# A change to a kernel

A Trainium2 kernel in Tile for eight cores. Each change is traced through the code before it is run; then its result is given, and at the end why.

## The inputs

From the reference program:

~~~python
kernel_name = 'mk_adj_preln_d2_adj_r2_7d0e90'
~~~

The reference program's inputs, by name, type and shape, before any split over the cores:

~~~text
x: bfloat16 [16, 512, 128]
adj: bfloat16 [512, 512]
L0_gnn_alpha_train: bfloat16 [512]
L0_gnn_w: bfloat16 [128, 128]
L0_gnn_d: bfloat16 [128]
L0_gnn_fc_in_w: bfloat16 [128, 128]
L0_gnn_fc_in_b: bfloat16 [128]
L1_gnn_Wc: bfloat16 [128, 128]
L1_gnn_bc: bfloat16 [128]
L1_gnn_g1: bfloat16 [128]
L1_gnn_be1: bfloat16 [128]
L1_gnn_Wq: bfloat16 [128, 128]
L1_gnn_Wk: bfloat16 [128, 128]
L1_gnn_Wv: bfloat16 [128, 128]
L1_gnn_Wo: bfloat16 [128, 128]
L1_gnn_bo: bfloat16 [128]
L1_gnn_g2: bfloat16 [128]
L1_gnn_be2: bfloat16 [128]
L1_gnn_W1: bfloat16 [128, 256]
L1_gnn_b1: bfloat16 [256]
L1_gnn_W2: bfloat16 [256, 128]
L1_gnn_b2: bfloat16 [128]
L1_gnn_g3: bfloat16 [128]
L1_gnn_be3: bfloat16 [128]
~~~

## The kernel

This version passes the check below.

~~~python
import contextlib
from math import comb
import concourse.bass as bass
from concourse import mybir
from concourse.replica_groups import get_cc_xor_peer_info
BF = mybir.dt.bfloat16
F = mybir.dt.float32
ALU = mybir.AluOpType
ACTF = mybir.ActivationFunctionType
AX = mybir.AxisListType
DT = 0.125
EPS = 1e-5
NEG = -30000.0
N_EIG = 6
def input_shard_spec():
    return {"x": (("core_a", "core_b", "hbm"), None, None)}
def kernel(tc, ins, outs):
    nc = tc.nc
    I = {k.replace("L0_gnn_", "a_").replace("L1_gnn_", ""): v for k, v in ins.items()}
    x_d, adj_d, out = I["x"], I["adj"], outs[0]
    V, S, G, P, SP = nc.vector, nc.scalar, nc.gpsimd, nc.tensor, nc.sync
    with (
        tc.sbuf_pool(name="cst", bufs=1) as cst,
        tc.sbuf_pool(name="wk", bufs=2) as wk,
        tc.psum_pool(name="ps", bufs=2) as ps,
        tc.psum_pool(name="pacc", bufs=1) as pacc,
        contextlib.ExitStack() as phase,
    ):
        phase.enter_context(tc.block(schedule_with_timeline_sim=True))
        def T(shape, dt=BF, name=None):
            return cst.tile(shape, dt, name=name)
        def W(shape, dt=BF, name=None, bufs=2):
            return wk.tile(shape, dt, name=name, bufs=bufs)
        def PS(shape, dt=F, tag="m"):
            return ps.tile(shape, dt, name=tag, tag=tag)
        def PX(shape, dt=F, tag="po"):
            return pacc.tile(shape, dt, name=tag, tag=tag)
        S.preload_act_table_set("natural_log_exp_and_others")
        pid = nc.partition_id()
        hi, lo2 = pid // 2, (pid % 2) * 2
        idn = T([128, 128], name="idn")
        G.memset(idn[:], 1.0)
        G.affine_select(out=idn[:], in_=idn[:], compare_op=ALU.is_equal, fill=0.0, base=0,
                        pattern=[[-1, 128]], channel_multiplier=1)
        xs = T([128, 2, 4, 128], name="xs")
        A = T([128, 4, 512], name="A")
        xv = x_d[:, :, :].rearrange("b (p t) d -> p b t d", t=4)
        av = adj_d[:, :].rearrange("(p t) m -> p t m", t=4)
        ac = T([128, 4], name="ac")
        w0 = T([128, 128], name="w0")
        colb = T([128, 10], name="colb")
        Wf = T([128, 128], name="Wf")
        def col(ap, i, n=1, eng=None):
            (eng or SP).dma_start(out=colb[:, i:i + n], in_=ap.rearrange("(k p) -> p k", p=128))
        SP.dma_start(out=A[:, 0:2], in_=av[:, 0:2])
        S.dma_start(out=A[:, 2:4], in_=av[:, 2:4])
        SP.dma_start(out=ac[:], in_=I["a_alpha_train"][:].rearrange("(p t) -> p t", t=4))
        S.dma_start(out=w0[:], in_=I["a_w"][:, :])
        col(I["a_d"][:], 0, eng=S)
        SP.dma_start(out=xs[:, 0], in_=xv[:, 0])
        SP.dma_start(out=xs[:, 1], in_=xv[:, 1])
        SP.dma_start(out=Wf[:], in_=I["a_fc_in_w"][:, :])
        col(I["a_fc_in_b"][:], 1)
        col(I["g1"][:], 2)
        col(I["be1"][:], 3)
        Wm = {}
        for n in ("Wc", "Wk", "Wq", "Wv", "Wo"):
            Wm[n] = T([128, 128], name=n)
            SP.dma_start(out=Wm[n][:], in_=I[n][:, :])
        rowt = T([128, 128], name="rowt")
        G.memset(rowt[:], 0.0)
        bro = T([128, 2, 128], name="bro")
        G.memset(bro[:], 0.0)
        col(I["g2"][:], 4)
        col(I["be2"][:], 5)
        col(I["b1"][:], 6, 2)
        SP.dma_start(out=bro[0:1, 0], in_=I["bc"][:].unsqueeze(0))
        SP.dma_start(out=bro[0:1, 1], in_=I["bo"][:].unsqueeze(0))
        SP.dma_start(out=rowt[0:1], in_=I["b2"][:].unsqueeze(0))
        SP.dma_start(out=rowt[1:2], in_=I["be2"][:].unsqueeze(0))
        W1 = T([128, 256], name="W1")
        SP.dma_start(out=W1[:], in_=I["W1"][:, :])
        W2 = T([128, 2, 128], name="W2")
        SP.dma_start(out=W2[:], in_=I["W2"][:, :].rearrange("(k p) d -> p k d", p=128))
        g3 = T([128, 128], name="g3")
        be3 = T([128, 128], name="be3")
        colf = T([128, 10], F, name="colf")
        warm = T([128, 512], name="warm")
        V.memset(warm[:], 0.0)
        nsel = T([128, 4, 128], name="nsel")
        V.memset(nsel[:], 0.0)
        ones = T([128, 128], name="ones")
        V.memset(ones[:], 1.0)
        epst = T([128, 1], F, name="epst")
        V.memset(epst[:], EPS)
        onef = T([128, 128], F, name="onef")
        V.memset(onef[:], 1.0)
        wps = PS([128, 512])
        for i in range(10):
            P.matmul(wps[:], lhsT=warm[:, 0:128], rhs=warm[:], start=True, stop=True)
        cc_ = T([128, 4], F, name="cc")
        V.tensor_scalar(cc_[:], ac[:], -1.0, 80.0, ALU.mult, ALU.min)
        S.activation(cc_[:], cc_[:], ACTF.Exp)
        V.tensor_scalar(cc_[:], cc_[:], 1.0, 2.0 / DT, ALU.add, ALU.mult)
        V.reciprocal(cc_[:], cc_[:])
        cch = T([128, 1], F, name="cch")
        V.tensor_copy(cch[:], cc_[:, bass.ds(hi, 1)])
        CIc = T([128, 128], name="CIc")
        V.tensor_scalar_mul(CIc[:], idn[:], cch[:, 0:1])
        nidn = T([128, 128], name="nidn")
        V.tensor_scalar_mul(nidn[:], idn[:], -1.0)
        V.tensor_copy(nsel[:, bass.ds(hi, 1), :], nidn[:].unsqueeze(1))
        CI = T([128, 4, 128], name="CI")
        for t in range(4):
            V.tensor_scalar_mul(CI[:, t], idn[:], cc_[:, t:t + 1])
        ccb = cc_[:].unsqueeze(2).to_broadcast([128, 4, 128])
        Av = A[:].rearrange("p t (q s) -> p t s q", s=4)
        Ah = T([128, 512], name="Ah")
        V.tensor_copy(Ah[:].unsqueeze(1), A[:, bass.ds(hi, 1), :])
        V.tensor_copy(colf[:, 0:1], colb[:, 0:1])
        dcl = T([128, 1], F, name="dcl")
        V.tensor_scalar(dcl[:], colf[:, 0:1], 0.0, 1.0, ALU.max, ALU.min)
        wp = PS([128, 128], BF)
        P.transpose(wp[:], w0[:], idn[:])
        wT = T([128, 128], name="wT")
        S.copy(wT[:], wp[:])
        wTd = T([128, 128], name="wTd")
        V.tensor_scalar(wTd[:], wT[:], dcl[:, 0:1], DT, ALU.mult, ALU.mult)
        R = T([128, 9, 128], name="R")
        G.tensor_copy(R[:, 0], idn[:])
        qp = PS([128, 128])
        P.matmul(qp[:], lhsT=wTd[:], rhs=wT[:], start=True, stop=True)
        V.scalar_tensor_tensor(R[:, 1], idn[:], 1.0 - DT, qp[:], ALU.mult, ALU.add)
        Ahv = Ah[:].rearrange("p (q s) -> p s q", s=4)
        p = PS([128, 4, 128], F, "s")
        for s in range(4):
            P.matmul(p[:, s], lhsT=Ahv[:, s], rhs=CIc[:], start=True, stop=False)
            P.matmul(p[:, s], lhsT=nsel[:, s], rhs=CIc[:], start=False, stop=True)
        for i in range(7):
            P.matmul(wps[:], lhsT=warm[:, 0:128], rhs=warm[:], start=True, stop=True)
        d_ = T([128, 4, 128], name="d1")
        V.tensor_tensor(d_[:], p[:], ccb, ALU.mult)
        P2g = T([128, 8, 2, 128], name="P2g")
        P3g = T([128, 8, 2, 128], name="P3g")
        hh = []
        for i in range(2):
            p = PS([128, 4, 128], F, "s")
            for m in range(4):
                for k in range(4):
                    P.matmul(p[:, m], lhsT=Av[:, k, m], rhs=d_[:, k], start=k == 0, stop=False)
                P.matmul(p[:, m], lhsT=nidn[:], rhs=d_[:, m], start=False, stop=True)
            h = T([128, 2, 128], name=f"Ph{i}")
            S.copy(h[:], p[:, bass.ds(lo2, 2), :])
            hh.append(h)
            if i == 0:
                d_ = T([128, 4, 128], name="d2")
                V.tensor_tensor(d_[:], p[:], ccb, ALU.mult)
        with tc.collective(replica_groups=[list(range(8))], shared_outs=[P2g[:], P3g[:]], sems=2) as cc:
            for i, (g, h) in enumerate(((P2g, hh[0]), (P3g, hh[1]))):
                cc.remote_dma_broadcast_einops(g[:].rearrange("p r s c -> p r (s c)"), h[:].rearrange("p s c -> p (s c)"),
                                               remote_sem=cc.sems[i], repeat="R p f -> S p R f")
            for i, g in enumerate((P2g, P3g)):
                cc.wait_inc(cc.sems[i], 16, acquire=[g[:]])
        def gt(g, s, n):
            return g[:, 2 * n + s // 2, s % 2]
        def gr(g, s):
            return g[:].rearrange("p (n h) s c -> p n h s c", h=2)[:, :, s // 2, s % 2]
        for a, lo, n in ((1, 1, 1), (2, 1, 2), (4, 1, 4)):
            p = PS([128, n, 128])
            P.matmul(p[:], lhsT=R[:, a], rhs=R[:, lo:lo + n], start=True, stop=True)
            V.tensor_copy(R[:, a + 1:a + 1 + n], p[:])
        AT = T([128, 4, 4, 128], name="AT")
        S2 = T([128, 4, 4, 128], name="S2")
        MB = T([128, 4, 512], name="MB")
        for s in range(4):
            p = PX([128, 4, 128], BF, "psm" if s % 2 else "po")
            for t in range(4):
                P.transpose(p[:, t], Av[:, t, s], idn[:])
            S.copy(AT[:, s], p[:])
            (V if s % 2 else G).tensor_tensor(S2[:, s], AT[:, s], Av[:, s], ALU.add)
        v = W([128, 4], name="v")
        V.memset(v[:], 1.0)
        irho = T([128, 1], F, name="irho")
        for it in range(N_EIG + 1):
            p = PX([128, 4])
            for j in range(4):
                for i in range(4):
                    P.matmul(p[:, j:j + 1], lhsT=S2[:, i, j], rhs=v[:, i:i + 1], start=i == 0, stop=i == 3)
            if it == N_EIG:
                break
            if it == 0:
                y = T([128, 4], F, name="y0")
                V.tensor_copy(y[:], p[:])
                tot = PX([128, 4])
                P.matmul(tot[:], lhsT=onef[:], rhs=y[:], start=True, stop=True)
                rt = T([128, 1], F, name="rtot")
                V.tensor_reduce(rt[:], tot[:], AX.X, ALU.add)
                V.tensor_scalar_mul(rt[:], rt[:], 1.0 / 512.0)
                V.reciprocal(irho[:], rt[:])
                p = y
            v = W([128, 4], name="v")
            V.tensor_scalar_mul(v[:], p[:], irho[:, 0:1])
        qd = T([128, 2, 4], F, name="qd")
        V.tensor_tensor(qd[:, 0], p[:], v[:], ALU.mult)
        V.tensor_tensor(qd[:, 1], v[:], v[:], ALU.mult)
        qs = T([128, 2], F, name="qs")
        V.tensor_reduce(qs[:], qd[:], AX.X, ALU.add)
        lp = PX([128, 2])
        P.matmul(lp[:], lhsT=onef[:], rhs=qs[:], start=True, stop=True)
        ld = T([128, 2], F, name="ld")
        V.tensor_copy(ld[:], lp[:])
        den = T([128, 1], F, name="den")
        V.scalar_tensor_tensor(den[:], ld[:, 1:2], 2e-8, ld[:, 0:1], ALU.mult, ALU.add)
        V.reciprocal(den[:], den[:])
        lam2 = T([128, 1], F, name="lam2")
        V.scalar_tensor_tensor(lam2[:], ld[:, 1:2], 4.0, den[:], ALU.mult, ALU.mult)
        def stats(src, mv, t0=0):
            st = W([128, 4, 6], F, name="st")
            for t in range(4):
                V.bn_stats(st[:, t], src[:, t])
            for t in range(4):
                V.bn_aggr(mv[:, t0 + t], st[:, t])
        def rstd_act(mv, n):
            ve = W([128, n], F, name=f"ve{n}")
            S.activation(ve[:], mv[:, :, 1], ACTF.Ln, bias=epst[:, 0:1])
            y = W([128, n], F, name=f"rs{n}", bufs=4)
            S.activation(y[:], ve[:], ACTF.Exp, scale=-0.5)
            return y
        def transpose4(src, tag):
            p = PS([128, 4, 128], BF, tag)
            for t in range(4):
                P.transpose(p[:, t], src[:, t], idn[:])
            return p
        mv8 = T([128, 8, 2], F, name="mv8")
        for b in range(2):
            stats(xs[:, b], mv8, 4 * b)
        rs8 = rstd_act(mv8, 8)
        nm8 = T([128, 4], F, name="nm8")
        V.scalar_tensor_tensor(nm8[:], mv8[:, 4:8, 0], -1.0, rs8[:, 4:8], ALU.mult, ALU.mult)
        x0 = []
        x0T = []
        for b in range(2):
            o = W([128, 4, 128], name="x0n")
            for t in range(4):
                j = 4 * b + t
                if b == 0:
                    V.tensor_scalar(o[:, t], xs[:, b, t], mv8[:, j, 0:1], rs8[:, j:j + 1], ALU.subtract, ALU.mult)
                else:
                    S.activation(o[:, t], xs[:, b, t], ACTF.Relu, scale=rs8[:, j:j + 1], bias=nm8[:, t:t + 1])
            if b == 0:
                V.tensor_scalar_max(o[:], o[:], 0.0)
            x0.append(o)
            tp = transpose4(o, "m")
            xt = W([128, 4, 128], name="x0T")
            (S.copy if b == 0 else V.tensor_copy)(xt[:], tp[:])
            x0T.append(xt)
        PT = T([128, 4, 4, 128], name="PT")
        for s2 in range(2):
            p = PS([128, 2, 4, 128], F, "s")
            for i in range(2):
                s = 2 * s2 + i
                for t in range(4):
                    P.matmul(p[:, i, t], lhsT=Av[:, t, s], rhs=CI[:, t], start=True, stop=t != s)
                    if t == s:
                        P.matmul(p[:, i, t], lhsT=nidn[:], rhs=CI[:, t], start=False, stop=True)
            S.copy(PT[:, 2 * s2:2 * s2 + 2], p[:])
        sid = {}
        for c in (1, 7):
            sid[c] = T([128, 128], name=f"sid{c}")
            V.tensor_scalar_mul(sid[c][:], idn[:], DT * c)
        sWf = {1: Wf}
        for c in (8, 28, 56, 70):
            sWf[c] = T([128, 128], name=f"sWf{c}")
            V.tensor_scalar_mul(sWf[c][:], Wf[:], float(c))
        UT = T([128, 4, 128], name="UT")
        Bm = T([128, 128], name="Bm")
        U = T([128, 4, 9], name="U")
        V.memset(U[:, :, 0], 1.0)
        V.tensor_copy(colf[:, 1:2], colb[:, 1:2])
        G.memset(UT[:], 0.0)
        G.memset(Bm[:], 0.0)
        bz = T([128, 9, 9], name="bz")
        G.memset(bz[:], 0.0)
        for j in range(9):
            G.tensor_scalar_mul(bz[:, j, j:j + 1], colf[:, 1:2], float(comb(8, j)))
        Gm = T([128, 9, 128], name="Gm")
        acc = T([128, 6, 128], F, name="acc")
        def acc_terms(k):
            for j in range(min(6, 8 - k)):
                c = DT * comb(j + k, j)
                if k == 0:
                    V.tensor_scalar_mul(acc[:, j], R[:, 0], c)
                else:
                    V.scalar_tensor_tensor(acc[:, j], R[:, k], c, acc[:, j], ALU.mult, ALU.add)
        for grp in ((6, 7, 8), (3, 4, 5), (0, 1, 2)):
            p = PS([128, 3, 128])
            for i, j in enumerate(grp):
                P.matmul(p[:, i], lhsT=sWf[comb(8, j)][:], rhs=R[:, 8 - j], start=True, stop=j > 7 or j < 6)
                for k in range(0, 8 - j if j >= 6 else 0):
                    P.matmul(p[:, i], lhsT=sid[comb(j + k, j)][:], rhs=R[:, k], start=False, stop=k == 7 - j)
            for k in range({6: 3, 3: 6, 0: 8}[grp[0]]):
                if k >= {6: 0, 3: 3, 0: 6}[grp[0]]:
                    acc_terms(k)
            if grp[0] >= 6:
                S.copy(Gm[:, grp[0]:grp[0] + 3], p[:])
            else:
                V.tensor_tensor(Gm[:, grp[0]:grp[0] + 3], p[:], acc[:, grp[0]:grp[0] + 3], ALU.add)
        def bias_chain():
            for j in range(2):
                p = PX([128, 4], F, "psm")
                for n in range(4):
                    for m in range(4):
                        P.matmul(p[:, n:n + 1], lhsT=PT[:, m, n], rhs=U[:, m, j:j + 1], start=m == 0, stop=m == 3)
                V.tensor_copy(U[:, :, j + 1], p[:])
            for j in range(2):
                p = PX([128, 4, 3], F, "psm")
                for n in range(4):
                    for m in range(4):
                        P.matmul(p[:, n], lhsT=gt(P3g, m, n), rhs=U[:, m, 3 * j:3 * j + 3], start=m == 0, stop=m == 3)
                V.tensor_copy(U[:, :, 3 * j + 3:3 * j + 6], p[:])
            p = PX([9, 4, 128], BF, "psm")
            for n in range(4):
                P.transpose(p[:, n], U[:, n], idn[:])
            V.tensor_copy(UT[0:9], p[:])
            p = PX([9, 128], F, "psm")
            for j in range(9):
                P.matmul(p[:], lhsT=bz[:, j], rhs=R[:, 8 - j], start=j == 0, stop=j == 8)
            V.tensor_copy(Bm[0:9], p[:])
        r = [None, None]
        xr = [None, None]
        VT = [[x0T[b]] for b in range(2)]
        TAG = ("s", "m")
        def baby(b, src, nm):
            p = PS([128, 4, 128], F, TAG[b])
            for s in range(4):
                P.matmul(p[:], lhsT=x0[b][:, s], rhs=src(s), start=s == 0, stop=s == 3)
            t_ = W([128, 4, 128], name=nm)
            S.copy(t_[:], p[:])
            VT[b].append(t_)
        def stage(b, i):
            p = PS([128, 4, 128], F, TAG[b])
            for t in range(4):
                for k in range(3):
                    P.matmul(p[:, t], lhsT=VT[b][k][:, t], rhs=Gm[:, 3 * i + k], start=k == 0, stop=i == 2 and k == 2)
                if i == 0:
                    P.matmul(p[:, t], lhsT=UT[:, t], rhs=Bm[:], start=False, stop=False)
                    P.matmul(p[:, t], lhsT=idn[:], rhs=xs[:, b, t], start=False, stop=False)
                if i < 2:
                    for s in range(4):
                        P.matmul(p[:, t], lhsT=gt(P3g, s, t), rhs=r[b][:, s], start=False, stop=s == 3)
            if i > 0:
                r[b] = W([128, 4, 128], name=f"r{b}")
                (V.tensor_copy if b else S.copy)(r[b][:], p[:])
            else:
                xr[b] = p
        def l0(b):
            baby(b, lambda s: PT[:, s], "V1T")
            baby(b, lambda s: gr(P2g, s), "V2T")
            if b == 0:
                bias_chain()
            stage(b, 2)
            stage(b, 1)
            stage(b, 0)
        l0(0)
        V.tensor_copy(colf[:, 2:8], colb[:, 2:8])
        SP.dma_start(out=g3[:], in_=I["g3"][:].partition_broadcast(128))
        SP.dma_start(out=be3[:], in_=I["be3"][:].partition_broadcast(128))
        Cm = T([128, 128], name="Cm")
        V.tensor_scalar_add(Cm[:], idn[:], -1.0 / 128.0)
        onesD = T([128, 128], name="onesD")
        G.memset(onesD[:], 1.0 / 128.0)
        blk = T([128, 128], name="blk")
        G.memset(blk[:], 0.0)
        for h in range(4):
            G.memset(blk[32 * h:32 * h + 32, 32 * h:32 * h + 32], 1.0)
        zer = T([128, 128], name="zer")
        G.memset(zer[:], 0.0)
        idf = T([128, 128], F, name="idf")
        G.tensor_copy(idf[:], idn[:])
        self_ = T([128, 4, 128], F, name="self")
        G.memset(self_[:], 0.0)
        for h in range(4):
            G.memset(self_[32 * h:32 * h + 1, h], 1.0)
        pw = T([128, 1], F, name="pw")
        G.memset(pw[:], -0.5)
        eps3 = T([128, 1], F, name="eps3")
        V.memset(eps3[:], EPS)
        tiny = T([128, 1], F, name="tiny")
        V.memset(tiny[:], 1e-37)
        def centre(w_ap, nm, k=1):
            m = T([128, k], F, name=nm + "_m")
            V.tensor_reduce(m[:], w_ap, AX.X, ALU.add)
            V.tensor_scalar_mul(m[:], m[:], 1.0 / 128.0)
            o = T([128, k, 128], name=nm + "_c")
            for i in range(k):
                V.tensor_scalar(o[:, i], w_ap[:, i], m[:, i:i + 1], None, ALU.subtract)
            return o
        Wcc = centre(Wm["Wc"][:].unsqueeze(1), "Wc")
        Woc = centre(Wm["Wo"][:].unsqueeze(1), "Wo")
        W2c = centre(W2[:], "W2", 2)
        broc = centre(bro[:], "bro", 2)
        ones4 = T([128, 512], name="ones4")
        G.memset(ones4[:], 1.0)
        r2c = centre(rowt[:].unsqueeze(1), "rw")
        rows4 = T([128, 4, 128], name="rows4")
        G.tensor_copy(rows4[:], r2c[:].to_broadcast([128, 4, 128]))
        W1g = T([128, 256], name="W1g")
        V.tensor_scalar_mul(W1g[:], W1[:], colf[:, 4:5])
        D2 = T([128, 128], name="D2")
        V.tensor_scalar_mul(D2[:], Cm[:], colf[:, 4:5])
        rowsyg = T([128, 4, 128], name="rowsyg")
        D2yg = T([128, 2, 128], name="D2yg")
        W2yg = T([128, 2, 2, 128], name="W2yg")
        G.tensor_copy(D2yg[:, 0], D2[:])
        G.tensor_tensor(D2yg[:, 1], D2[:], g3[:], ALU.mult)
        for k in range(2):
            G.tensor_copy(rowsyg[:, 2 * k], rows4[:, 0])
            G.tensor_tensor(rowsyg[:, 2 * k + 1], rows4[:, 0], g3[:], ALU.mult)
            G.tensor_copy(W2yg[:, k, 0], W2c[:, k])
            G.tensor_tensor(W2yg[:, k, 1], W2c[:, k], g3[:], ALU.mult)
        bvec = T([128, 2], F, name="bvec")
        p = PX([128, 2], F, "psm")
        for k in range(2):
            P.matmul(p[:, k:k + 1], lhsT=W1[:, k * 128:(k + 1) * 128], rhs=colb[:, 5:6], start=True, stop=True)
        V.tensor_tensor(bvec[:], p[:], colf[:, 6:8], ALU.add)
        SCL = 1.0 / (32.0 ** 0.5)
        LIM = 60.0 / SCL
        CAP = 1e27
        xb3 = [None, None]
        last_exp = [None]
        fl = [None]
        def fill(n, src):
            for _ in range(n if fl[0] is not None else 0):
                P.matmul(fl[0][:], lhsT=zer[:], rhs=src, start=True, stop=True)
        def t_rstd(yT, nm, tag, after=None, act_sq=False):
            sq = W([128, 512], name="sq")
            if act_sq:
                S.activation(sq[:], yT[:], ACTF.Square)
            else:
                yb = W([128, 512], name="yb")
                V.tensor_copy(yb[:], yT[:])
                V.tensor_tensor(sq[:], yb[:], yb[:], ALU.mult)
            vp = PS([128, 512], F, tag)
            P.matmul(vp[:], lhsT=onesD[:], rhs=sq[:], start=True, stop=True)
            fill(2, sq[:])
            lg = W([128, 512], F, name="lg")
            ln = S.activation(lg[:], vp[:], ACTF.Ln, bias=eps3[:, 0:1])
            if after is not None:
                tc.add_manual_dep(ln.ins, after.ins.name, NOSYNC, reason="one table switch")
            last_exp[0] = S.activation(lg[:], lg[:], ACTF.Exp, scale=-0.5)
            o = W([128, 4, 128], name=nm)
            V.tensor_tensor(o[:].rearrange("p a b -> p (a b)"), yT[:], lg[:], ALU.mult)
            if after is None:
                fill(3, o[:].rearrange("p a b -> p (a b)"))
            return o
        def l1_pre(b, tag):
            fl[0] = PX([128, 512]) if b == 0 else None
            mv = W([128, 4, 2], F, name="mv", bufs=4)
            stats(xr[b], mv)
            xc = W([128, 2, 128], F, name="xc")
            if b == 0:
                for t in (0, 1):
                    V.tensor_scalar(xc[:, t], xr[b][:, t], mv[:, t, 0:1], 0.0, ALU.subtract, ALU.max)
            rs = rstd_act(mv, 4)
            nm = W([128, 4], F, name="nm")
            if b == 0:
                V.scalar_tensor_tensor(nm[:], mv[:, :, 0], -1.0, rs[:], ALU.mult, ALU.mult)
            else:
                G.tensor_tensor(nm[:], mv[:, :, 0], rs[:], ALU.mult)
                G.tensor_scalar_mul(nm[:], nm[:], -1.0)
            xh = W([128, 4, 128], name="xh")
            for t in ((2, 3) if b == 0 else range(4)):
                S.activation(xh[:, t], xr[b][:, t], ACTF.Relu, scale=rs[:, t:t + 1], bias=nm[:, t:t + 1])
            if b == 0:
                for t in (0, 1):
                    V.tensor_scalar_mul(xh[:, t], xc[:, t], rs[:, t:t + 1])
            tp = transpose4(xh, tag)
            xhT = W([128, 4, 128], name="xhT")
            S.copy(xhT[:], tp[:])
            p = PS([128, 4, 128], F, tag)
            for s in range(4):
                P.matmul(p[:], lhsT=xh[:, s], rhs=AT[:, s], start=s == 0, stop=s == 3)
            xb3[b] = W([128, 4, 128], F, name="xb3")
            V.tensor_tensor(xb3[b][:], xr[b][:], be3[:].unsqueeze(1).to_broadcast([128, 4, 128]), ALU.add)
            xpT = W([128, 4, 128], name="xpT")
            V.scalar_tensor_tensor(xpT[:], p[:], lam2[:, 0:1], xhT[:], ALU.mult, ALU.subtract)
            z = PS([128, 512], F, tag)
            P.matmul(z[:], lhsT=broc[:, 0], rhs=ones4[:], start=True, stop=False)
            P.matmul(z[:], lhsT=Wcc[:, 0], rhs=xpT[:], start=False, stop=True)
            zn = t_rstd(z, "zn", tag, act_sq=True)
            x1T = W([128, 4, 128], name="x1T")
            hT = W([128, 4, 128], name="hT")
            V.tensor_scalar(hT[:], zn[:], colf[:, 2:3], colf[:, 3:4], ALU.mult, ALU.add)
            V.tensor_scalar_max(hT[:], hT[:], 0.0)
            V.tensor_tensor(x1T[:], hT[:], xhT[:], ALU.add)
            qT = W([128, 512], name="qT")
            kT = W([128, 512], name="kT")
            p = PS([128, 512], F, tag)
            P.matmul(p[:], lhsT=Wm["Wq"][:], rhs=x1T[:], start=True, stop=True)
            S.copy(qT[:], p[:])
            p = PS([128, 512], F, tag)
            P.matmul(p[:], lhsT=Wm["Wk"][:], rhs=x1T[:], start=True, stop=True)
            V.tensor_copy(kT[:], p[:])
            fill(3, x1T[:].rearrange("p a b -> p (a b)"))
            vv = W([128, 4, 128], name="vv")
            p = PS([128, 4, 128], F, tag)
            for t in range(4):
                P.matmul(p[:, t], lhsT=x1T[:, t], rhs=Wm["Wv"][:], start=True, stop=True)
            S.copy(vv[:], p[:])
            return dict(x1T=x1T, qT=qT, kT=kT, vv=vv)
        def gate(c, tag):
            qT, kT = c["qT"], c["kT"]
            sqq = W([128, 2, 512], name="sqq")
            V.tensor_tensor(sqq[:, 0], qT[:], qT[:], ALU.mult)
            V.tensor_tensor(sqq[:, 1], kT[:], kT[:], ALU.mult)
            p = PS([128, 512], F, tag)
            for i in range(2):
                P.matmul(p[:], lhsT=blk[:], rhs=sqq[:, i], start=i == 0, stop=i == 1)
            mx = W([128, 1], F, name="mx")
            V.tensor_reduce(mx[:], p[:], AX.X, ALU.max)
            safe = W([128, 1], F, name="safe")
            V.tensor_single_scalar(safe[:], mx[:], LIM, ALU.is_le)
            c["safe"] = safe
        def attn(b, c):
            qT, kT, vv = c["qT"], c["kT"], c["vv"]
            po = PX([128, 512], F, "po")
            psm = PX([128, 512], F, "psm")
            Ep = None
            for i in range(7 * b):
                P.matmul(psm[:], lhsT=zer[:], rhs=qT[:], start=i == 0, stop=False)
            for mt in range(4):
                E = W([128, 4, 512], name="E", bufs=3)
                sp = [PS([128, 2, 512], F, "s") for _ in range(2)]
                for h in range(4):
                    P.matmul(sp[h // 2][:, h % 2], lhsT=kT[32 * h:32 * h + 32, mt * 128:(mt + 1) * 128],
                             rhs=qT[32 * h:32 * h + 32, :], start=True, stop=True, tile_position=(32 * h, 0))
                if Ep is not None and mt == 1 and b == 0:
                    for h in range(3 if b == 0 else 1):
                        P.matmul(po[:], lhsT=zer[:], rhs=Ep[:, h], start=False, stop=False)
                Ep = E
                for hp in range(2):
                    last_exp[0] = S.activation(E[:, 2 * hp:2 * hp + 2], sp[hp][:], ACTF.Exp, scale=SCL)
                    V.tensor_tensor(E[:, 2 * hp:2 * hp + 2], E[:, 2 * hp:2 * hp + 2],
                                    MB[:, mt].unsqueeze(1).to_broadcast([128, 2, 512]), ALU.min)
                for h in range(4):
                    P.matmul(po[32 * h:32 * h + 32, :], lhsT=vv[:, mt, 32 * h:32 * h + 32], rhs=E[:, h],
                             start=mt == 0, stop=mt == 3, tile_position=(0, 32 * h))
                for h in range(4):
                    P.matmul(psm[32 * h:32 * h + 32, :], lhsT=ones[:, 0:32], rhs=E[:, h],
                             start=mt == 0 and b == 0, stop=mt == 3, tile_position=(0, 32 * h))
            if b == 1:
                wt = PS([128, 512], F, "s")
                for _ in range(6):
                    P.matmul(wt[:], lhsT=zer[:], rhs=E[:, 3], start=True, stop=True)
            rc = W([128, 512], F, name="rc")
            S.activation(rc[:], psm[:], ACTF.Ln, bias=tiny[:, 0:1])
            last_exp[0] = S.activation(rc[:], rc[:], ACTF.Exp, scale=-1.0)
            V.tensor_tensor(c["oT"][:], po[:], rc[:], ALU.mult)
        def exact_attn(b, c):
            def masked(mask):
                mk = W([128, 512], F, name="mk")
                V.tensor_single_scalar(mk[:], mask, 0.0, ALU.is_gt)
                ng = W([128, 512], F, name="ng")
                V.tensor_scalar(ng[:], mk[:], -1.0, 1e9, ALU.add, ALU.mult)
                def one(p):
                    sm = W([128, 512], F, name="sm")
                    V.scalar_tensor_tensor(sm[:], p, SCL, mk[:], ALU.mult, ALU.mult)
                    V.tensor_tensor(sm[:], sm[:], ng[:], ALU.add)
                    return sm
                return one
            def heads(lhs, rhs, i):
                for h in range(4):
                    p = PS([128, 512], F, "m")
                    P.matmul(p[:], lhsT=lhs[32 * h:32 * h + 32, i * 128:(i + 1) * 128], rhs=rhs[32 * h:32 * h + 32, :],
                             start=True, stop=True, tile_position=(32 * h, 0))
                    yield p[:]
            Mx = W([128, 4, 128], F, name="Mx", bufs=1)
            V.memset(Mx[:], 0.0)
            for nt in range(4):
                mk = W([128, 4, 128], name="mkn")
                V.tensor_copy(mk[:], Av[:, nt])
                one = masked(mk[:].rearrange("p a b -> p (a b)"))
                for h, p in enumerate(heads(c["qT"], c["kT"], nt)):
                    V.tensor_reduce(Mx[:, nt, 32 * h:32 * h + 1], one(p)[:], AX.X, ALU.max)
            p = PS([128, 4, 128], F, "m")
            for nt in range(4):
                P.matmul(p[:, nt], lhsT=Mx[:, nt], rhs=idf[:], start=True, stop=True)
            RM = W([128, 512], F, name="RM", bufs=1)
            V.tensor_copy(RM[:], p[:].rearrange("p a b -> p (a b)"))
            MX = W([128, 4, 512], F, name="MX", bufs=1)
            for h in range(4):
                p = PS([128, 512], F, "m")
                P.matmul(p[:], lhsT=self_[:, h], rhs=RM[:], start=True, stop=True)
                V.tensor_copy(MX[:, h], p[:])
            po = PX([128, 512], F, "po")
            psm = PX([128, 512], F, "psm")
            for mt in range(4):
                one = masked(MB[:, mt])
                for h, p in enumerate(heads(c["kT"], c["qT"], mt)):
                    sm = one(p)
                    V.tensor_tensor(sm[:], sm[:], MX[:, h], ALU.subtract)
                    e = W([128, 512], name="ee")
                    last_exp[0] = S.activation(e[:], sm[:], ACTF.Exp)
                    for o_, l in ((po, c["vv"][:, mt, 32 * h:32 * h + 32]), (psm, ones[:, 0:32])):
                        P.matmul(o_[32 * h:32 * h + 32, :], lhsT=l, rhs=e[:], start=mt == 0, stop=mt == 3,
                                 tile_position=(0, 32 * h))
            rc = W([128, 512], F, name="rc")
            V.reciprocal(rc[:], psm[:])
            V.tensor_tensor(c["oT"][:], po[:], rc[:], ALU.mult)
        def mid(b, c, tag, after=None):
            y = PS([128, 512], F, tag)
            P.matmul(y[:], lhsT=broc[:, 1], rhs=ones4[:], start=True, stop=False)
            P.matmul(y[:], lhsT=Cm[:], rhs=c["x1T"][:], start=False, stop=False)
            P.matmul(y[:], lhsT=Woc[:, 0], rhs=c["oT"][:], start=False, stop=True)
            return t_rstd(y, "x2T", tag, after, after is None)
        def ffn(b, x2T, tag, after):
            mT = W([128, 2, 4, 128], name="mT")
            pp = PS([128, 2, 4, 128], F, "s") if tag == "s" else None
            ps_ = [PS([128, 4, 128], F, tag)[:] if pp is None else pp[:, k] for k in range(2)]
            for k, p in enumerate(ps_):
                P.matmul(p, lhsT=W1g[:, k * 128:(k + 1) * 128], rhs=x2T[:], start=True, stop=True)
            for k, p in enumerate(ps_):
                ge = S.activation(mT[:, k], p, ACTF.Gelu, bias=bvec[:, k:k + 1])
                tc.add_manual_dep(ge.ins, after.ins.name, NOSYNC, reason="one table switch")
            return mT, ge
        NOSYNC = mybir.DependencyInfo(mybir.DependencyClass.NoSync, mybir.DependencyReason.DATA)
        def table(name, after):
            t = S.preload_act_table_set(name)
            tc.add_manual_dep(t.ins, after.ins.name, NOSYNC, reason="one table switch")
            return t
        def tail_a(b, x2T, tag):
            if tag == "s":
                yy = PS([128, 2, 4, 128], F, "s")
                yy = [yy[:, hf] for hf in range(2)]
            else:
                yy = [PS([128, 4, 128], F, "m")[:] for _ in range(2)]
            for hf in range(2):
                P.matmul(yy[hf], lhsT=ones[:], rhs=rowsyg[:], start=True, stop=False)
                for t in range(2):
                    P.matmul(yy[hf][:, 2 * t:2 * t + 2], lhsT=x2T[:, 2 * hf + t], rhs=D2yg[:], start=False, stop=False)
            return yy
        def tail(b, yy, mT, o, after=None):
            for k in range(2):
                for t in (2, 3, 0, 1):
                    i = 2 * (t % 2)
                    P.matmul(yy[t // 2][:, i:i + 2], lhsT=mT[:, k, t], rhs=W2yg[:, k], start=False, stop=k == 1 and t % 2 == 1)
            y, yg = [[u_[:, 2 * t + k] for u_ in yy for t in range(2)] for k in range(2)]
            mv = W([128, 4, 2], F, name="mv", bufs=4)
            st = W([128, 4, 6], F, name="st2")
            jk = W([128, 2, 128], name="jk")
            act = after is not None
            for t in range(2):
                if act:
                    S.activation(jk[:, t], y[2 + t], ACTF.Square, scale=128.0 ** -0.5, accum_out=mv[:, 2 + t, 1:2])
                else:
                    V.bn_stats(st[:, 2 + t], y[2 + t])
                V.bn_stats(st[:, t], y[t])
            for t in range(2 if act else 4):
                V.bn_aggr(mv[:, t], st[:, t])
            ve = W([128, 4], F, name="vet")
            rs = W([128, 4], F, name="rst")
            if after is None:
                G.tensor_scalar_add(ve[:], mv[:, :, 1], EPS)
                G.tensor_tensor(rs[:], ve[:], pw[:, 0:1].to_broadcast([128, 4]), ALU.pow)
            else:
                l = S.activation(ve[:], mv[:, :, 1], ACTF.Ln, bias=eps3[:, 0:1])
                tc.add_manual_dep(l.ins, after.ins.name, NOSYNC, reason="one table switch")
                S.activation(rs[:], ve[:], ACTF.Exp, scale=-0.5)
            for t in range(4):
                V.scalar_tensor_tensor(o[:, t], yg[t], rs[:, t:t + 1], xb3[b][:, t], ALU.mult, ALU.add)
        gath = [T([128, 8, 512], name=f"gath{b}") for b in range(2)]
        for b in range(2):
            G.memset(gath[b][:], 0.0)
        C = [l1_pre(0, "s")]
        l0(1)
        rmx = T([128, 4, 256], name="rmx")
        V.tensor_tensor(rmx[:], A[:, :, 0:256], A[:, :, 256:512], ALU.max)
        V.tensor_tensor(rmx[:, :, 0:128], rmx[:, :, 0:128], rmx[:, :, 128:256], ALU.max)
        V.tensor_tensor(rmx[:, :, 0:64], rmx[:, :, 0:64], rmx[:, :, 64:128], ALU.max)
        V.tensor_tensor(rmx[:, :, 0:32], rmx[:, :, 0:32], rmx[:, :, 32:64], ALU.max)
        V.tensor_tensor(rmx[:, :, 0:16], rmx[:, :, 0:16], rmx[:, :, 16:32], ALU.max)
        rm4 = T([128, 4], F, name="rm4")
        V.tensor_reduce(rm4[:], rmx[:, :, 0:16], AX.X, ALU.max)
        dmin = T([128, 1], F, name="dmin")
        V.tensor_reduce(dmin[:], rm4[:], AX.X, ALU.min)
        for s in range(4):
            V.tensor_scalar(MB[:, s], AT[:, s].rearrange("p a b -> p (a b)"), 0.0, CAP, ALU.is_gt, ALU.mult)
        C.append(l1_pre(1, "m"))
        ov = out[:, :, :].rearrange("(r b) (p t) d -> b p r (t d)", b=2, t=4)
        for b in range(2):
            C[b]["oT"] = W([128, 512], name="oT")
            C[b]["o"] = W([128, 4, 128], name="o")
        attn(0, C[0])
        x2a = mid(0, C[0], "m")
        attn(1, C[1])
        for b in range(2):
            gate(C[b], "m")
        u = T([128, 1], F, name="u")
        V.tensor_tensor(u[:], C[0]["safe"][:], C[1]["safe"][:], ALU.mult)
        V.tensor_scalar(dmin[:], dmin[:], 0.0, None, ALU.is_gt)
        V.tensor_tensor(u[:], u[:], dmin[:], ALU.mult)
        p = PS([128, 1], F, "m")
        P.matmul(p[:], lhsT=onef[:], rhs=u[:], start=True, stop=True)
        ui = T([128, 1], mybir.dt.int32, name="ui")
        V.tensor_single_scalar(ui[:], p[:], 127.5, ALU.is_gt)
        def tail_slow(b, x2T, mT, o, after):
            y = PS([128, 4, 128], F, "m")
            P.matmul(y[:], lhsT=ones[:], rhs=rows4[:], start=True, stop=False)
            for t in range(4):
                P.matmul(y[:, t], lhsT=x2T[:, t], rhs=D2[:], start=False, stop=False)
                for k in range(2):
                    P.matmul(y[:, t], lhsT=mT[:, k, t], rhs=W2c[:, k], start=False, stop=k == 1 and t == 3)
            mv = W([128, 4, 2], F, name="mv", bufs=4)
            stats(y, mv)
            ve = W([128, 4], F, name="vet")
            l = S.activation(ve[:], mv[:, :, 1], ACTF.Ln, bias=eps3[:, 0:1])
            tc.add_manual_dep(l.ins, after.ins.name, NOSYNC, reason="one table switch")
            rs = W([128, 4], F, name="rst")
            S.activation(rs[:], ve[:], ACTF.Exp, scale=-0.5)
            fg = W([128, 4, 128], F, name="fg", bufs=1)
            for t in range(4):
                V.scalar_tensor_tensor(fg[:, t], y[:, t], rs[:, t:t + 1], g3[:], ALU.mult, ALU.mult)
            V.tensor_tensor(o[:], fg[:], xb3[b][:], ALU.add)
        gt_ = table("gelu_and_others", last_exp[0])
        m0, ge = ffn(0, x2a, "m", gt_)
        x2b = mid(1, C[1], "s", table("natural_log_exp_and_others", ge))
        m1, _ = ffn(1, x2b, "s", table("gelu_and_others", last_exp[0]))
        tail(0, tail_a(0, x2a, "m"), m0, C[0]["o"])
        ya1 = tail_a(1, x2b, "s")
        ok = nc.values_load(ui[0:1, 0:1], engines=[mybir.EngineType.PE, mybir.EngineType.Activation, mybir.EngineType.DVE],
                            min_val=0, max_val=1)
        fl[0] = None
        def fallback(b):
            with tc.If(ok == 0):
                exact_attn(b, C[b])
                x2 = mid(b, C[b], "m")
                m, ge = ffn(b, x2, "m", last_exp[0])
                tail_slow(b, x2, m, C[b]["o"], table("natural_log_exp_and_others", ge))
        def deliver(cc, b):
            for arm in tc.SwitchCoreId([mybir.EngineType.Pool]):
                rank = arm.logical % 8
                if rank:
                    to = get_cc_xor_peer_info(arm.logical, rank, node_id_4=arm.node_id_4)
                    cc.remote_dma(gath[b][:, rank], C[b]["o"][:].rearrange("p t d -> p (t d)"), remote_sem=cc.sems[b],
                                  pid=to.peer_pid, routing_id=to.peer_routing_id, dma_engine_mask=to.peer_dma_mask)
                else:
                    if b == 0:
                        cc.wait_entry_barrier(synchronizes=[g[:] for g in gath])
                    inc = 0
                    for r in range(1, 8):
                        fr = get_cc_xor_peer_info(arm.logical + r, r, node_id_4=arm.node_id_4)
                        inc += bin(fr.peer_dma_mask).count("1")
                    cc.wait_inc(cc.sems[b], inc, acquire=[gath[b][:]])
            SP.dma_start(out=ov[b][:, 0], in_=C[b]["o"][:].rearrange("p t d -> p (t d)"))
            SP.dma_start(out=ov[b][:, 1:8], in_=gath[b][:, 1:8])
        phase.close()
        fallback(0)
        with tc.collective(replica_groups=[list(range(8))], shared_outs=[g[:] for g in gath], sems=2) as cc:
            deliver(cc, 0)
            with tc.block(schedule_with_timeline_sim=True):
                tail(1, ya1, m1, C[1]["o"], S.preload_act_table_set("natural_log_exp_and_others"))
            fallback(1)
            deliver(cc, 1)
~~~

## The check

Each version is built for the chip and then run in the instruction-level simulator with its race detector on. The run must end, and the outputs must be finite and agree with the reference within bounds. A version can fail by a data race, a semaphore race, a deadlock, NaN or inf, wrong values, a read of memory that it has not written, or a refusal by the build. The simulator fills memory that was never written with NaN and refuses most reads of bytes that still belong to an earlier tile. Tile gives a tile its slot at its first write; tiles of one tag take their slots in the order in which the code first writes them, while other ready work may be reordered; a deadlock over slots is found when the kernel is built.

## Change 1, to the kernel above

~~~diff
--- before.py
+++ after.py
@@ -497,7 +497,7 @@
             kT = W([128, 512], name="kT")
             p = PS([128, 512], F, tag)
             P.matmul(p[:], lhsT=Wm["Wq"][:], rhs=x1T[:], start=True, stop=True)
-            S.copy(qT[:], p[:])
+            S.mul(qT[:], p[:], 60.0)
             p = PS([128, 512], F, tag)
             P.matmul(p[:], lhsT=Wm["Wk"][:], rhs=x1T[:], start=True, stop=True)
             V.tensor_copy(kT[:], p[:])
~~~

### Trace

1. The diff has one hunk, in `l1_pre`. `S.copy(qT[:], p[:])` becomes `S.mul(qT[:], p[:], 60.0)`. It touches `qT` (bf16 [128, 512], tag `qT`, bufs 2) and the PSUM tile `p` of tag "s" for b=0 and "m" for b=1. No shape, tag, semaphore or index changes.

2. Legality and order. The multiply runs on ScalarE, reads fp32 PSUM and writes bf16 SBUF, as the copy did. The Trainium skill's ScalarE page lists multiplying by a constant among that engine's operations. The source is written by `P.matmul(p[:], lhsT=Wm["Wq"][:], rhs=x1T[:], start=True, stop=True)` just before, and the accesses are the same as before. Slots, races and deadlock have no new term, since no tile is added and Tile tracks the dependencies by access.

3. Who reads `qT`? `attn` uses it as `rhs=qT[32 * h:32 * h + 32, :]` for the scores, and with zero weights in `P.matmul(psm[:], lhsT=zer[:], rhs=qT[:], ...)`, giving 0 while finite. `gate` squares it, and `exact_attn` uses it in `heads`. No reader divides by 60, and `SCL = 1.0 / (32.0 ** 0.5)` = 0.1768 is unchanged. So every logit becomes 60 times the intended one, on both the fast and the exact path.

4. Does the fast path overflow? `S.activation(E..., sp[hp][:], ACTF.Exp, scale=SCL)` gives inf in bf16 once the scaled logit exceeds about 88.7. Then `MB[:, mt]` is 0 or `CAP` = 1e27, and the `ALU.min` turns inf into 1e27 or 0. With a logit above ln(1e27) = 62.2 the value is capped, so the `E` left for the matmuls stays finite. The inf exists in `E` between the activation and the min. Whether such a passing inf is flagged is not printed.

5. How large are the logits? `hT` is a normalised value times g1 plus be1, rectified, plus `xhT`, a rectified LN output, so x1 entries are of order 1. The weights' scale lies in `setup_float32`, which is not printed. With 1/sqrt(128)-like weights, q and k entries have size about 1, and the original logits are about 1 in size; times 60 gives tens, up to some hundreds. With weights of about 0.02, q entries are near 0.3 and the logits near 0.1 to 0.5 after SCL; times 60 gives about 6 to 30. Either way the softmax changes from nearly flat to nearly one-hot.

6. Does the gate catch this? `V.tensor_reduce(mx[:], p[:], AX.X, ALU.max)` takes the max of |q|²+|k|² per head, and `LIM = 60.0 / SCL` = 339.4. |q|² grows by 3600. With q entries 0.3, |q|² is about 2.9, times 3600 about 10400, above 339. Then `safe` is 0, the ones matmul gives less than 127.5, `ui` is 0, and `tc.If(ok == 0)` runs `exact_attn`. Does that branch repair the result? It reads the same `c["qT"]`, so it computes a stable softmax of the wrong logits.

7. NaN on the fast path first? If a column's exponentials all underflow, psm is 0, and `Ln` with bias `tiny` = 1e-37 gives about -85.2; `Exp` with scale -1.0 gives 1e37, times po = 0, giving 0. At the cap, psm reaches at most 512·1e27, and po is finite. With small logits `mid` sees a finite `oT`, and its squares: its entries are averages of the values vv, near order 1. Very small psm such as 1e-38 gives a ratio near or below 1. No NaN is produced.

8. The exact branch: `sm` is masked logit, with `ng` = -1e9 for masked entries, less the row max, so exponentials are at most near 1. The row max entry contributes about 1, since bf16 mask copies agree and `RM` comes through fp32 matmuls. psm is thus nonzero and the reciprocal is finite. Unprinted: whether `heads` with tag "m" in two slots under `tc.If` had any trouble, but its code is unchanged and was built before.

9. Does the wrong softmax reach the outputs? `oT` goes through `Woc` into `y`, is normalised in `t_rstd`, and enters the feed-forward and the last norm. The residual `xb3` adds x and be3, so the attention share is diluted. Could the bounds hide it? An average over the roughly many neighbours replaced by nearly one neighbour's value changes `oT` by about the spread of v, comparable with x1's projection; after two norms that is a change of order tenths in an output of order 1. If the weights were very small, the share would be smaller; those bounds and weights are not printed.

10. Ranking. Wrong values comes first: a factor of 60 with no inverse on either path. Next is a possible flag on the transient inf in `E`, which depends on the weights and on the checker. Races, hangs and refusals have no support. The forecast is finite outputs away from the reference, with a residual chance that small weights hide the change.

Verdict before the run: it gives wrong values (chance of passing: 14 in 100).

### Result

The version produced NaN or inf.

~~~text
concourse.bass_interp.WorkerFailure: Worker process crashed during simulation: 1 (exit code 1), 2 (exit code 1), 3 (exit code 1), 4 (exit code 1), 5 (exit code 1), 6 (exit code 1), 7 (exit code 1), 8 (exit code 1)
Worker 1 raised bass_rust.NonfiniteError: dt.float32@s_1188_set:[[1024, 128], [1, 1024]]_acted has 18561 nonfinite elements, 14.160919189453125%
(The other workers' errors are in this exception's `raised`, and on stderr.)
~~~

## Why change 1 failed

Another version passed the same check. Against the failing version (the hunks that bear on the fault; 3 others are left out):

~~~diff
--- before.py
+++ after.py
@@ -424,8 +424,7 @@
             P.matmul(p[:, k:k + 1], lhsT=W1[:, k * 128:(k + 1) * 128], rhs=colb[:, 5:6], start=True, stop=True)
         V.tensor_tensor(bvec[:], p[:], colf[:, 6:8], ALU.add)
         SCL = 1.0 / (32.0 ** 0.5)
-        LIM = 60.0 / SCL
-        CAP = 1e27
+        LIM = 80.0 / SCL
         xb3 = [None, None]
         last_exp = [None]
         fl = [None]
@@ -453,6 +452,27 @@
             if after is None:
                 fill(3, o[:].rearrange("p a b -> p (a b)"))
             return o
+        def gate(c, tg):
+            qT, kT = c["qT"], c["kT"]
+            sqq = W([128, 2, 512], name="sqq")
+            V.tensor_tensor(sqq[:, 0], qT[:], qT[:], ALU.mult)
+            V.tensor_tensor(sqq[:, 1], kT[:], kT[:], ALU.mult)
+            p = tg([128, 4, 4])
+            for t in range(4):
+                for i in range(2):
+                    P.matmul(p[:, t], lhsT=sqq[:, i, 128 * t:128 * t + 128], rhs=hd4[:], start=i == 0, stop=i == 1)
+            mx = W([128, 1], F, name="mx")
+            V.tensor_reduce(mx[:], p[:].rearrange("p a b -> p (a b)"), AX.X, ALU.max)
+            good = W([128, 1], F, name="good")
+            V.tensor_single_scalar(good[:], mx[:], LIM, ALU.is_le)
+            p = tg([128, 1])
+            P.matmul(p[:], lhsT=onef[:], rhs=good[:], start=True, stop=True)
+            c["safe"] = W([128, 1], F, name="safe")
+            V.tensor_single_scalar(c["safe"][:], p[:], 127.5, ALU.is_gt)
+            c["scl"] = W([128, 1], F, name="scl")
+            V.tensor_scalar(c["scl"][:], p[:], 127.5, SCL, ALU.is_gt, ALU.mult)
+            c["qg"] = W([128, 512], name="qg")
+            V.tensor_scalar_mul(c["qg"][:], qT[:], c["safe"][:, 0:1])
         def l1_pre(b, tag):
             fl[0] = PX([128, 512]) if b == 0 else None
             mv = W([128, 4, 2], F, name="mv", bufs=4)
@@ -497,51 +517,41 @@
             kT = W([128, 512], name="kT")
             p = PS([128, 512], F, tag)
             P.matmul(p[:], lhsT=Wm["Wq"][:], rhs=x1T[:], start=True, stop=True)
-            S.mul(qT[:], p[:], 60.0)
+            S.copy(qT[:], p[:])
             p = PS([128, 512], F, tag)
             P.matmul(p[:], lhsT=Wm["Wk"][:], rhs=x1T[:], start=True, stop=True)
             V.tensor_copy(kT[:], p[:])
             fill(3, x1T[:].rearrange("p a b -> p (a b)"))
-            vv = W([128, 4, 128], name="vv")
+            c = dict(x1T=x1T, qT=qT, kT=kT)
+            gate(c, (lambda sh: PX(sh, F, "psm")) if b == 0 else (lambda sh: PS(sh, F, tag)))
+            c["vv"] = vv = W([128, 4, 128], name="vv")
             p = PS([128, 4, 128], F, tag)
             for t in range(4):
                 P.matmul(p[:, t], lhsT=x1T[:, t], rhs=Wm["Wv"][:], start=True, stop=True)
             S.copy(vv[:], p[:])
-            return dict(x1T=x1T, qT=qT, kT=kT, vv=vv)
-        def gate(c, tag):
-            qT, kT = c["qT"], c["kT"]
-            sqq = W([128, 2, 512], name="sqq")
-            V.tensor_tensor(sqq[:, 0], qT[:], qT[:], ALU.mult)
-            V.tensor_tensor(sqq[:, 1], kT[:], kT[:], ALU.mult)
-            p = PS([128, 512], F, tag)
-            for i in range(2):
-                P.matmul(p[:], lhsT=blk[:], rhs=sqq[:, i], start=i == 0, stop=i == 1)
-            mx = W([128, 1], F, name="mx")
-            V.tensor_reduce(mx[:], p[:], AX.X, ALU.max)
-            safe = W([128, 1], F, name="safe")
-            V.tensor_single_scalar(safe[:], mx[:], LIM, ALU.is_le)
-            c["safe"] = safe
+            return c
         def attn(b, c):
-            qT, kT, vv = c["qT"], c["kT"], c["vv"]
+            kT, vv = c["kT"], c["vv"]
             po = PX([128, 512], F, "po")
             psm = PX([128, 512], F, "psm")
             Ep = None
             for i in range(7 * b):
-                P.matmul(psm[:], lhsT=zer[:], rhs=qT[:], start=i == 0, stop=False)
+                P.matmul(psm[:], lhsT=zer[:], rhs=c["qg"][:], start=i == 0, stop=False)
             for mt in range(4):
                 E = W([128, 4, 512], name="E", bufs=3)
+                qs_, scl = c["qg"], SCL
                 sp = [PS([128, 2, 512], F, "s") for _ in range(2)]
                 for h in range(4):
                     P.matmul(sp[h // 2][:, h % 2], lhsT=kT[32 * h:32 * h + 32, mt * 128:(mt + 1) * 128],
-                             rhs=qT[32 * h:32 * h + 32, :], start=True, stop=True, tile_position=(32 * h, 0))
+                             rhs=qs_[32 * h:32 * h + 32, :], start=True, stop=True, tile_position=(32 * h, 0))
                 if Ep is not None and mt == 1 and b == 0:
                     for h in range(3 if b == 0 else 1):
                         P.matmul(po[:], lhsT=zer[:], rhs=Ep[:, h], start=False, stop=False)
                 Ep = E
                 for hp in range(2):
-                    last_exp[0] = S.activation(E[:, 2 * hp:2 * hp + 2], sp[hp][:], ACTF.Exp, scale=SCL)
+                    last_exp[0] = S.activation(E[:, 2 * hp:2 * hp + 2], sp[hp][:], ACTF.Exp, scale=scl)
                     V.tensor_tensor(E[:, 2 * hp:2 * hp + 2], E[:, 2 * hp:2 * hp + 2],
-                                    MB[:, mt].unsqueeze(1).to_broadcast([128, 2, 512]), ALU.min)
+                                    MB[:, mt].unsqueeze(1).to_broadcast([128, 2, 512]), ALU.mult)
                 for h in range(4):
                     P.matmul(po[32 * h:32 * h + 32, :], lhsT=vv[:, mt, 32 * h:32 * h + 32], rhs=E[:, h],
                              start=mt == 0, stop=mt == 3, tile_position=(0, 32 * h))
~~~

The change multiplies q by 60 in `S.mul(qT[:], p[:], 60.0)`, and no line divides it out. In `attn`, `S.activation(E[:, 2 * hp:2 * hp + 2], sp[hp][:], ACTF.Exp, scale=SCL)` takes the exponential of these logits, and an fp32 exponential is inf above about 88.7. The message shows fp32 of 128 by 1024 with suffix `_acted`: this activation on `sp[hp]`, a tile named `s` with 2 × 512 = 1024 elements per partition, and the only activation of that width that q reaches. Of 131072 elements, 18561 are nonfinite, which is 14.16%. Undoing the 60, those logits exceed only about 1.48, which the original copy handles easily. The check lists "NaN or inf" as a failure, and the message shows that it is raised on an intermediate result during the run.

The third hunk shown cures it with `S.copy(qT[:], p[:])`. The three hunks together also move the guard ahead of the exponential: `gate` zeroes q unless |q|²+|k|² stays within `LIM = 80.0 / SCL`, which bounds every scaled logit by 80. In the passing kernel the same Exp was unguarded and is written before `gate`; small logits protected it.

`ALU.min` with `MB` turns inf into 1e27 or 0, and `exact_attn` then overwrites `oT`. That branch still uses 60 times q, so wrong values are a separate fault, not run. By the code the clamp leaves no inf in `E`; the message comes from the simulator's check of the activation's own result.

On a chip. Only the checker objects to this; by the code and the pages no harm to the result on a chip follows (not run).

The trace in hindsight. Step 4 found the fault and let it go: "Whether such a passing inf is flagged is not printed." The check does not say whether it covers an inf on the way, but it lists "NaN or inf" apart from wrong values, and the message shows that such an inf stops the run before any output is compared. Step 4 also put the inf in bf16 `E`; the message reports it in fp32, before that store.

Step 10 then ranked wrong values first, though the comparison comes only at the end of the run, and left the inf as a possible flag. Step 5 had already said that ordinary weights give "some hundreds", above the 88.7 of step 4. The exact weights are not printed, but that estimate met the limit and should have decided the order.

Step 6 could have gone further. A scaled logit above 88.7 means q·k above about 502, so the largest |q|²+|k|² exceeds 339.4 and the fallback must run. It runs after the Exp and cannot prevent it. The uncompensated factor of step 3 is a real second fault; the repaired version does not have it.

To carry over. When a change scales the input of an exponential, compare the new largest argument with about 88.7 at the activation itself. A clamp or fallback that comes later does not satisfy a check that rejects inf on the way.
